# A change to a kernel

A Trainium2 kernel in Tile. Each change is traced through the code before it is run; then its result is given, and at the end why.

## The inputs

From the reference program:

~~~python
kernel_name = 'mk_conv_attn_hybrid_d4_conv_nchw128_0f295e'
~~~

The reference program's inputs, by name, type and shape:

~~~text
x: float32 [16, 128, 28, 28]
L0_conv_W: float32 [128, 128, 3, 3]
L1_conv_w1: float32 [128, 128, 3, 3]
L1_conv_w2: float32 [128, 128, 3, 3]
L1_conv_gamma1: float32 [128]
L1_conv_beta1: float32 [128]
L1_conv_mean1: float32 [128]
L1_conv_var1: float32 [128]
L1_conv_gamma2: float32 [128]
L1_conv_beta2: float32 [128]
L1_conv_mean2: float32 [128]
L1_conv_var2: float32 [128]
L2_attn_W: float32 [128, 128]
L2_attn_v: float32 [128]
L2_ffn_router_w: float32 [128, 8]
L2_ffn_router_b: float32 [8]
L2_ffn_expert_w: float32 [8, 128, 128]
L2_ffn_expert_b: float32 [8, 128]
L3_attn_W: float32 [384, 128]
L3_attn_b: float32 [384]
L3_ffn_sigma: float32 [16]
L3_ffn_phi: float32 [4096, 16]
L3_ffn_M_u: float32 [4, 3, 128, 128]
L3_ffn_M_phi_plus: float32 [4, 16, 128, 128]
L3_ffn_M_phi_minus: float32 [4, 16, 128, 128]
L3_ffn_log_weights: float32 [4]
L3_ffn_gumbel: float32 [4]
~~~

## The kernel

This version passes the check below. Parts that the changes do not touch are left out, as marked.

~~~python
from contextlib import ExitStack
import concourse.bass as bass
import concourse.tile as tile
from concourse import bass_isa, mybir
from concourse._compat import with_exitstack
from concourse.masks import make_identity
F32 = mybir.dt.float32
U8 = mybir.dt.uint8
AF = mybir.ActivationFunctionType
ALU = mybir.AluOpType
AX = mybir.AxisListType
PSUM = bass.MemoryType.PSUM
B, C, HW = 16, 128, 28
T = HW * HW
P = 128
PR, PC = 2 * HW + 4, HW + 2
OR = 2 * HW + 2
ROWS = [0, 14, 29, 43]
NCK = 14 * HW
TAPS = [(dy, dx) for dy in range(3) for dx in range(3)]
ACT_TAPS = [0, 2, 6, 8]
MAX_TAPS = [(1,), (3, 4), (5, 7)]
KINDS = [("a", 0), ("m", (1,)), ("a", 2), ("m", (3, 4)), ("a", 6), ("m", (5, 7)), ("a", 8)]
# ... lines 24 to 31 stand in the diff
NS = 4
NAR = 3
class Steps:
    def __init__(self, *gens):
        self.gens = [g for g in gens if g is not None]
    def step(self, n=1):
        while n and self.gens:
            try:
                next(self.gens[0])
                n -= 1
            except StopIteration:
                self.gens.pop(0)
    def drain(self):
        while self.gens:
            self.step()
def bc(ap, axis, n):
    ap = ap.unsqueeze(axis)
    return ap.to_broadcast([n if i == axis else s for i, s in enumerate(ap.shape)])
def rows_of(ap, n):
    return ap.unsqueeze(0).to_broadcast([n, ap.shape[0]])
@with_exitstack
def kernel_body(ctx: ExitStack, tc: tile.TileContext, a: dict, out: bass.AP):
    nc = tc.nc
    keep = ctx.enter_context(tc.tile_pool(name="keep", bufs=1))
    ident = keep.tile([P, P], F32, name="ident")
    make_identity(nc, ident)
    ones = keep.tile([P, P], F32, name="ones")
    nc.vector.memset(ones, 1.0)
    mhalf = keep.tile([P, NK], F32, name="mhalf")
    nc.vector.memset(mhalf, -0.5)
    levels = keep.tile([P, B, T], U8, name="levels")
    conv_layers(tc, a, levels, ident, ones, mhalf)
    token_layers(tc, a, out, levels, ident, ones, mhalf)
def rsqrt(nc, out, x, eps, mhalf):
    nc.vector.tensor_scalar(out, x, eps, None, ALU.add)
    nc.gpsimd.tensor_tensor(out, out, mhalf, ALU.pow)
@with_exitstack
def conv_layers(ctx, tc, a, levels, ident, ones, mhalf):
    nc = tc.nc
    const = ctx.enter_context(tc.tile_pool(name="a_const", bufs=1))
    xpool = ctx.enter_context(tc.tile_pool(name="a_x", bufs=2))
    small = ctx.enter_context(tc.tile_pool(name="a_small", bufs=2))
    abspool = ctx.enter_context(tc.tile_pool(name="a_abs", bufs=8))
    maxpool = ctx.enter_context(tc.tile_pool(name="a_max", bufs=8))
    ypool = ctx.enter_context(tc.tile_pool(name="a_y", bufs=3))
    psacc = ctx.enter_context(tc.tile_pool(name="a_acc", bufs=1, space=PSUM))
    psm = ctx.enter_context(tc.tile_pool(name="a_psm", bufs=4, space=PSUM))
    NP = B // 2
    def load_x(p):
        x = xpool.tile([P, 2, T], F32, tag="x", name=f"x{p}")
# ... lines 82 to 84 left out
    w0 = const.tile([P, 9, P], F32, name="w0")
    nc.scalar.dma_start(w0, a["L0_conv_W"])
    wq = {}
    for name in ("L1_conv_w1", "L1_conv_w2"):
        wq[name] = const.tile([P, 9, P], F32, name=name)
        nc.scalar.dma_start(wq[name], a[name])
    bnp = const.tile([P, 8], F32, name="bnp")
    for i, name in enumerate(("gamma1", "beta1", "mean1", "var1", "gamma2", "beta2", "mean2", "var2")):
        nc.sync.dma_start(bnp[:, i : i + 1], a["L1_conv_" + name].unsqueeze(1))
    sel = {}
    for name, factor in (("a", -1.0), ("m", -2.0)):
        sel[name] = const.tile([P, 63], F32, name="sel_" + name)
        nc.vector.memset(sel[name], 0.0)
        nc.vector.memset(sel[name][:, 31:32], factor)
    grp = const.tile([P, P], F32, name="grp")
    nc.gpsimd.memset(grp, 0.25)
    g3 = grp.rearrange("p (g c) -> p g c", c=4)
    nc.gpsimd.affine_select(out=g3, in_=g3, pattern=[[-4, 32], [0, 4]], base=0, channel_multiplier=1,
                            compare_op=ALU.is_ge, fill=0.0)
    nc.gpsimd.affine_select(out=g3, in_=g3, pattern=[[4, 32], [0, 4]], base=3, channel_multiplier=-1,
                            compare_op=ALU.is_ge, fill=0.0)
    pads = [const.tile([P, PR, PC], F32, name=f"pad{i}") for i in range(2)]
    x1p = const.tile([P, PR, PC], F32, name="x1p")
    q1p = const.tile([P, PR, PC], F32, name="q1p")
    for t in (*pads, x1p, q1p):
        nc.vector.memset(t, 0.0)
    nw0 = const.tile([P, 9, P], F32, name="nw0")
    nc.scalar.mul(nw0, w0, -1.0)
    wsum = const.tile([P, P], F32, name="wsum")
    flat = [k for ks in MAX_TAPS for k in ks]
    nc.vector.tensor_tensor(wsum, w0[:, flat[0], :], w0[:, flat[1], :], ALU.add)
    for k in flat[2:]:
        nc.vector.tensor_tensor(wsum, wsum, w0[:, k, :], ALU.add)
    sw_ps = psm.tile([P, 512], F32, tag="psm", name="sw_ps")
    nc.tensor.matmul(sw_ps[:, :1], wsum, ones[:, :1], start=True, stop=True)
    sw = const.tile([P, 1], F32, name="sw")
    nc.vector.tensor_copy(sw, sw_ps[:, :1])
    def quantized_weights():
        for name, w in wq.items():
            nc.scalar.activation(w, w, AF.Tanh)
            mx = small.tile([P, 1], F32, tag="mx", name="mx_" + name)
            nc.vector.tensor_reduce(mx, w.rearrange("p k f -> p (k f)"), AX.X, ALU.max, apply_absolute_value=True)
# ... lines 127 to 137 left out
    def norms():
        for i, unit in ((0, NLEV), (1, NLEV * NLEV)):
# ... lines 140 to 143 left out
            bias = const.tile([P, 1], F32, name=f"bias{i}")
# ... lines 145 to 151 left out
    def group_norm(p):
        x, pad = xs[p], pads[p % 2]
        stats = small.tile([P, 2, 2, 6], F32, tag="stats", name=f"stats{p}")
        mv = small.tile([P, 2, 2], F32, tag="mv", name=f"mv{p}")
        for im in range(2):
            for h in range(2):
                nc.vector.bn_stats(stats[:, im, h, :], x[:, im, h * NCK : (h + 1) * NCK])
            nc.vector.bn_aggr(mv[:, im, :], stats[:, im])
        yield
        ps = psm.tile([P, 512], F32, tag="psm", name=f"gm_ps{p}")
        nc.tensor.matmul(ps[:, :2], grp, mv[:, :, 0], start=True, stop=True)
        gm = small.tile([P, 2], F32, tag="gm", name=f"gm{p}")
        nc.vector.tensor_copy(gm, ps[:, :2])
        dev = small.tile([P, 2], F32, tag="dev", name=f"dev{p}")
        nc.vector.tensor_tensor(dev, mv[:, :, 0], gm, ALU.subtract)
        nc.vector.tensor_tensor(dev, dev, dev, ALU.mult)
        nc.vector.tensor_tensor(dev, dev, mv[:, :, 1], ALU.add)
        yield
        ps = psm.tile([P, 512], F32, tag="psm", name=f"gv_ps{p}")
        nc.tensor.matmul(ps[:, :2], grp, dev, start=True, stop=True)
        rstd = small.tile([P, 2], F32, tag="rstd", name=f"rstd{p}")
        rsqrt(nc, rstd, ps[:, :2], 1e-5, mhalf[:, :2])
        yield
        for im in range(2):
            nc.vector.tensor_scalar(
                inner(pad, im), x[:, im, :].rearrange("p (h w) -> p h w", w=HW),
                gm[:, im : im + 1], rstd[:, im : im + 1], ALU.subtract, ALU.mult,
            )
            yield
    def window(t, tap, row, n):
        dy, dx = TAPS[tap]
        return t[:, row + dy : row + dy + n, dx : dx + HW]
    def l1_distances(p, background):
        pad = pads[p % 2]
        accs = [psacc.tile([P, 512], F32, tag=f"acc{c}", name=f"acc{p}_{c}") for c in range(4)]
        for i, k in enumerate(flat):
            for c in range(4):
                nc.tensor.matmul(accs[c][:, :NCK], ones, window(pad, k, ROWS[c], 14), start=i == 0, stop=False)
        for m in range(32):
            for kind, taps in KINDS:
                made = []
                for j in range(4):
                    f = 32 * j + m
                    if kind == "a":
                        d = abspool.tile([P, OR, HW], F32, tag="abs", name=f"abs{p}_{f}_{taps}")
                        nc.scalar.activation(d, window(pad, taps, 0, OR), AF.Abs, bias=nw0[:, taps, f : f + 1])
                    else:
                        d = maxpool.tile([P, OR, HW], F32, tag="max", name=f"max{p}_{f}_{taps[0]}")
                        nc.vector.tensor_scalar(d, window(pad, taps[0], 0, OR), w0[:, taps[0], f : f + 1], None, ALU.max)
                        for k in taps[1:]:
                            nc.vector.scalar_tensor_tensor(
                                d, window(pad, k, 0, OR), w0[:, k, f : f + 1], d, ALU.max, ALU.add)
                    made.append(d)
# ... lines 205 to 213 left out
                background.step()
        background.drain()
        for c in range(4):
            im, r = divmod(ROWS[c], 29)
            nc.vector.scalar_tensor_tensor(
                inner(x1p, im)[:, r : r + 14, :], accs[c][:, :NCK].rearrange("p (h w) -> p h w", w=HW), sw,
                xs[p][:, im, r * HW : r * HW + NCK].rearrange("p (h w) -> p h w", w=HW), ALU.add, ALU.add,
            )
    def conv(src, w, c):
        ps = psm.tile([P, 512], F32, tag="psm", name="conv_ps")
        for i, k in enumerate(CONV_TAPS):
            nc.tensor.matmul(ps[:, :NCK], w[:, k, :], window(src, k, ROWS[c], 14),
                             start=i == 0, stop=i == len(CONV_TAPS) - 1)
        return ps
    def quantized_convs(p):
        for c in range(4):
            im, r = divmod(ROWS[c], 29)
            ps = conv(x1p, wq["L1_conv_w1"], c)
            y = ypool.tile([P, 14, HW], F32, tag="y", name=f"y1_{p}_{c}")
            yf = y.rearrange("p h w -> p (h w)")
            nc.scalar.activation(yf, ps[:, :NCK], AF.Relu, bias=bn[0][1], scale=bn[0][0])
            nc.vector.tensor_scalar(yf, yf, 1.0, NLEV, ALU.min, ALU.mult)
            nc.vector.tensor_scalar(inner(q1p, im)[:, r : r + 14, :], y, MAGIC, MAGIC, ALU.add, ALU.subtract)
            yield
        for c in range(4):
            im, r = divmod(ROWS[c], 29)
            ps = conv(q1p, wq["L1_conv_w2"], c)
            y = ypool.tile([P, 14, HW], F32, tag="y", name=f"y2_{p}_{c}")
            yf = y.rearrange("p h w -> p (h w)")
            nc.scalar.activation(yf, ps[:, :NCK], AF.Identity, bias=bn[1][1], scale=bn[1][0])
            nc.vector.tensor_tensor(y, y, inner(x1p, im)[:, r : r + 14, :], ALU.add)
            nc.vector.tensor_scalar(yf, yf, 0.0, 1.0, ALU.max, ALU.min)
            nc.vector.tensor_scalar(yf, yf, NLEV, MAGIC, ALU.mult, ALU.add)
            nc.vector.tensor_scalar(levels[:, 2 * p + im, r * HW : r * HW + NCK], yf, MAGIC, None, ALU.subtract)
            yield
    Steps(group_norm(0)).drain()
    for p in range(NP):
        if p + 1 < NP:
            xs[p + 1] = load_x(p + 1)
        l1_distances(p, Steps(
            *((quantized_weights(), norms()) if p == 0 else (quantized_convs(p - 1),)),
# ... lines 255 to 260 stand in the diff
    const = ctx.enter_context(tc.tile_pool(name="b_const", bufs=1))
# ... lines 262 to 268 stand in the diff
        return psm.tile([P, 512], F32, tag="psm", name=name)
    def load(name, shape, src, eng=None):
        t = const.tile(shape, F32, name=name)
        (eng or nc.sync).dma_start(t, src)
        return t
    wa = load("wa", [P, P], a["L2_attn_W"])
    vz = const.tile([P, 63], F32, name="vz")
# ... lines 276 to 282 stand in the diff
    for i in range(NT):
        nc.sync.dma_start(eb[NE * i : NE * i + NE, i, :], a["L2_ffn_expert_b"])
    wqkv = load("wqkv", [P, 3 * P], a["L3_attn_W"])
    bqk = const.tile([P, 2], F32, name="bqk")
    for i in range(2):
# ... lines 288 to 316 stand in the diff
    m_ar = const.tile([P, NAR, P], F32, name="m_ar")
    mask = const.tile([P, TH], F32, name="mask")
    def spectral_weights():
        lw = two.tile([P, NS], F32, tag="lw", name="lw")
        nc.sync.dma_start(lw, rows_of(a["L3_ffn_log_weights"], P))
        gu = two.tile([P, NS], F32, tag="gu", name="gu")
        nc.sync.dma_start(gu, rows_of(a["L3_ffn_gumbel"], P))
        sg = const.tile([P, NK], F32, name="sg")
        nc.sync.dma_start(sg, rows_of(a["L3_ffn_sigma"], P))
        quarter = const.tile([P, NK], F32, name="quarter")
        nc.vector.memset(quarter, 0.25)
        nc.gpsimd.tensor_tensor(sg, sg, quarter, ALU.pow)
        nc.vector.tensor_tensor(lw, lw, gu, ALU.add)
        s1 = two.tile([P, 1], F32, tag="s1", name="s1")
        nc.vector.tensor_reduce(s1, lw, AX.X, ALU.max)
        nc.vector.tensor_scalar(lw, lw, s1, None, ALU.subtract)
        nc.scalar.activation(lw, lw, AF.Exp)
        nc.vector.tensor_reduce(s1, lw, AX.X, ALU.add)
        nc.vector.reciprocal(s1, s1)
        soft = const.tile([P, NS], F32, name="soft")
        nc.vector.tensor_scalar(soft, lw, s1, None, ALU.mult)
        yield
        hard = const.tile([P, NS], F32, name="hard")
        nc.vector.tensor_reduce(s1, soft, AX.X, ALU.max)
        nc.vector.tensor_scalar(hard, soft, s1, None, ALU.is_equal)
        nc.vector.tensor_tensor(hard, hard, falling[:, :NS], ALU.mult)
        nc.vector.tensor_reduce(s1, hard, AX.X, ALU.max)
        nc.vector.tensor_scalar(hard, hard, s1, None, ALU.is_equal)
        w = const.tile([P, NS], F32, name="mix")
        nc.vector.tensor_tensor(w, hard, soft, ALU.subtract)
        nc.vector.tensor_tensor(w, w, soft, ALU.add)
        nc.vector.tensor_scalar(mask, ones[:, :1].to_broadcast([P, TH]), hard[:, 0:1], None, ALU.mult)
        for i in range(1, NS):
            nc.vector.tensor_scalar(mask[:, : TH >> i], mask[:, : TH >> i], hard[:, i : i + 1], None, ALU.add)
        yield
        def mixed(dst, src):
            nc.vector.tensor_scalar(dst, src[:, 0], w[:, 0:1], None, ALU.mult)
# ... lines 354 to 367 stand in the diff
                got.append(t)
            me, mo = m_even[:, k : k + 2, :], m_odd[:, k : k + 2, :]
            mixed(me, got[0])
            mixed(mo, got[1])
            yield
            s = bc(sg[:, k : k + 2], 2, P)
            dif = got[0][:, 0]
            nc.vector.tensor_tensor(dif, me, mo, ALU.subtract)
            nc.vector.tensor_tensor(me, me, mo, ALU.add)
# ... lines 377 to 492 stand in the diff
            n = min(3, NT - i0)
# ... lines 494 to 505 stand in the diff
                                               ALU.mult, ALU.add)
# ... lines 507 to 542 stand in the diff
                nc.vector.scalar_tensor_tensor(cur, pick, -2.0, cur, ALU.mult, ALU.add)
            picks.append(pick)
            yield
        nc.vector.tensor_tensor(den, den, r1, ALU.add)
# ... lines 547 to 656 stand in the diff
                s = 2 + par - j
                nc.tensor.matmul(acc[par][:, :TH], m_ar[:, j, :], ut[:, s : s + 2 * TH - 1 : 2],
                                 start=j == 0, stop=False)
            yield
        jobs = [(k, odd, par) for k in range(NK) for odd in range(2) for par in range(2)]
        def mix(job, u):
            k, odd, par = job
            to = par ^ odd
# ... lines 665 to 688 stand in the diff
            nc.vector.tensor_tensor(s, s, tt[:, par : par + 2 * TH - 1 : 2], ALU.add)
        nc.sync.dma_start(out[b], y)
        yield
    Steps(head(0)).drain()
    for b in range(B):
        prev = b - 1
        scores(
            b,
            Steps(attend(prev) if b else None),
            Steps(
                *((experts(prev), linear_attention(prev), spectral(prev)) if b else (spectral_weights(), bands())),
                head(b + 1) if b + 1 < B else None,
# ... lines 701 to 703 left out
def _laid_out(inputs):
    import numpy as np
    got = {k: np.asarray(v) for k, v in inputs.items()}
    got["x"] = got["x"].reshape(B, C, T)
    for name in ("L0_conv_W", "L1_conv_w1", "L1_conv_w2"):
        got[name] = got[name].transpose(1, 2, 3, 0).reshape(P, 9, P)
    got["L2_attn_W"] = got["L2_attn_W"].T
    got["L3_attn_W"] = got["L3_attn_W"].T
    phi = got["L3_ffn_phi"][:T].reshape(TH, 2, NK).transpose(1, 2, 0).reshape(2 * NK, TH)
    got["L3_ffn_phi"] = np.concatenate([np.zeros((2 * NK, HB - 1), phi.dtype), phi], axis=1)
    return {k: np.ascontiguousarray(v) for k, v in got.items()}
def kernel(**inputs):
    import concourse.bacc as _bacc
    from concourse.bass_utils import run_bass_kernel_spmd as _run
# ... lines 718 to 724 left out
    out = nc.dram_tensor("out_0_dram", (B, C, T), F32, kind="ExternalOutput").ap()
# ... lines 726 to 729 left out
~~~

## The check

Each version is built for the chip and then run in the instruction-level simulator with its race detector on. The run must end, and the outputs must be finite and agree with the reference within bounds. A version can fail by a data race, a semaphore race, a deadlock, NaN or inf, wrong values, a read of memory that it has not written, or a refusal by the build. The simulator fills memory that was never written with NaN and refuses most reads of bytes that still belong to an earlier tile. Tile gives a tile its slot at its first write; tiles of one tag take their slots in the order in which the code first writes them, while other ready work may be reordered; a deadlock over slots is found when the kernel is built. The race detector takes semaphore waits and drains, with what follows from them, as order. Queue order serves between TensorE's matmuls and transposes, except in the row-tile case below; on another engine it does not order a compute instruction's write after an earlier compute instruction's read, whatever the distance. It also counts as data races, when nothing orders them, two engines on one PSUM bank and 32-partition quadrant, reads included; two matmuls from different row tiles of one tiling mode into one bank and quadrant; and two Pool instructions in which different Q7 cores both read or both write the same 16 partitions, the cores being counted from each operand's start partition. A wait on an engine's compute instruction covers its earlier compute instructions. Most reads of SBUF or PSUM bytes last written under another tensor's name are refused, padding included.

## Change 1, to the kernel above

~~~diff
--- before.py
+++ after.py
@@ -24,8 +24,11 @@
 CONV_TAPS = [1, 2, 3, 4, 5, 6, 7]
 MAGIC = 12582912.0
 NLEV = 15.0
-TB, NT = 112, 7
-HB, NH = 98, 4
+TB, NT, Q = 112, 7, 28
+TW = NT * P
+HB = 98
+WIN = T // 2 + 2
+SPAN = T // 2 + TB
 TH = T // 2
 NE = 8
 NK = 16
@@ -255,6 +258,12 @@
             group_norm(p + 1) if p + 1 < NP else None,
         ))
     Steps(quantized_convs(NP - 1)).drain()
+def blk(ap, i):
+    return ap[:, i * P : (i + 1) * P]
+def cols(ap, lo, n):
+    return ap[:, lo // Q * 32 : (lo + n) // Q * 32].rearrange("p (n c) -> p n c", c=32)[:, :, :Q]
+def in_rows(ap):
+    return ap.rearrange("p (n c) -> p n c", c=Q)
 @with_exitstack
 def token_layers(ctx, tc, a, out, levels, ident, ones, mhalf):
     nc = tc.nc
@@ -262,7 +271,8 @@
     one = ctx.enter_context(tc.tile_pool(name="b_one", bufs=1))
     two = ctx.enter_context(tc.tile_pool(name="b_two", bufs=2))
     three = ctx.enter_context(tc.tile_pool(name="b_three", bufs=3))
-    pss = ctx.enter_context(tc.tile_pool(name="b_pss", bufs=1, space=PSUM))
+    ring = ctx.enter_context(tc.tile_pool(name="b_ring", bufs=5))
+    pss = ctx.enter_context(tc.tile_pool(name="b_pss", bufs=2, space=PSUM))
     psacc = ctx.enter_context(tc.tile_pool(name="b_psacc", bufs=2, space=PSUM))
     psm = ctx.enter_context(tc.tile_pool(name="b_psm", bufs=4, space=PSUM))
     def ps(name):
@@ -276,7 +286,7 @@
     nc.vector.memset(vz, 0.0)
     nc.sync.dma_start(vz[:, 31:32], a["L2_attn_v"].unsqueeze(1))
     rw = load("rw", [P, NE], a["L2_ffn_router_w"])
-    rb = load("rb", [TB, NE], rows_of(a["L2_ffn_router_b"], TB))
+    rb = load("rb", [P, NE], rows_of(a["L2_ffn_router_b"], P))
     ew = load("ew", [P, NE, P], a["L2_ffn_expert_w"].rearrange("e d c -> d e c"))
     eb = const.tile([P, NT, P], F32, name="eb")
     nc.vector.memset(eb, 0.0)
@@ -288,29 +298,54 @@
         nc.sync.dma_start(bqk[:, i : i + 1], a["L3_attn_b"][i * P : (i + 1) * P].unsqueeze(1))
     bqk1 = const.tile([P, 2], F32, name="bqk1")
     nc.vector.tensor_scalar(bqk1, bqk, 1.0, None, ALU.add)
-    bv = load("bv", [TB, P], rows_of(a["L3_attn_b"][2 * P : 3 * P], TB))
-    causal = const.tile([TB, TB], F32, name="causal")
+    bv = load("bv", [P, P], rows_of(a["L3_attn_b"][2 * P : 3 * P], P))
+    causal = const.tile([P, P], F32, name="causal")
     nc.gpsimd.memset(causal, 1.0)
-    nc.gpsimd.affine_select(out=causal, in_=causal, pattern=[[1, TB]], base=0, channel_multiplier=-1,
+    nc.gpsimd.affine_select(out=causal, in_=causal, pattern=[[1, P]], base=0, channel_multiplier=-1,
                             compare_op=ALU.is_ge, fill=0.0)
     falling = const.tile([P, NE], F32, name="falling")
     for e in range(NE):
         nc.vector.memset(falling[:, e : e + 1], float(NE - e))
-    band = const.tile([HB, 2 * NK, TH], F32, name="band")
-    flip = const.tile([HB, HB], F32, name="flip")
+    picks_tokens = const.tile([P, TB], F32, name="picks_tokens")
+    nc.vector.tensor_copy(picks_tokens.rearrange("p (q c) -> p q c", c=Q),
+                          ident.rearrange("p (q c) -> p q c", c=32)[:, :, :Q])
+    held = const.tile([P, 1], F32, name="held")
+    nc.vector.tensor_reduce(held, picks_tokens, AX.X, ALU.add)
+    nowhere = const.tile([P, 1], F32, name="nowhere")
+    nc.vector.tensor_scalar(nowhere, held, 1.0, 1e30, ALU.subtract, ALU.mult)
+    nc.vector.tensor_scalar(bv, bv, held, None, ALU.mult)
+    near = const.tile([P, SPAN], F32, name="near")
+    far = const.tile([P, SPAN], F32, name="far")
+    nc.gpsimd.memset(near, 0.0)
+    nc.gpsimd.memset(far, 0.0)
+    for q in range(4):
+        rows = slice(32 * q, 32 * q + 32)
+        for t, sign, base, op, fill in (
+            (near, 1, 0, ALU.not_equal, 0.5), (near, -1, 1, ALU.is_gt, 1.0),
+            (far, 1, -T // 2, ALU.not_equal, 0.5), (far, 1, -T // 2, ALU.is_ge, 1.0),
+        ):
+            nc.gpsimd.affine_select(out=t[rows], in_=t[rows], pattern=[[sign, SPAN]], base=base - sign * Q * q,
+                                    channel_multiplier=-sign, compare_op=op, fill=fill)
+    nc.vector.tensor_tensor(near, near, far, ALU.mult)
+    nc.vector.tensor_scalar(near, near, held, None, ALU.mult)
+    band = const.tile([P, 2 * NK, TH], F32, name="band")
+    flip = const.tile([P, P], F32, name="flip")
     nc.gpsimd.memset(flip, 0.0)
-    nc.gpsimd.affine_select(out=flip, in_=flip, pattern=[[1, HB]], base=1 - HB, channel_multiplier=1,
+    nc.gpsimd.affine_select(out=flip, in_=flip, pattern=[[1, P]], base=1 - P, channel_multiplier=1,
                             compare_op=ALU.not_equal, fill=1.0)
     def bands():
         phi = a["L3_ffn_phi"]
         row = phi.shape[1]
+        low = P - HB
         for r in range(0, 2 * NK, 2):
-            t = two.tile([HB, 2, TH], F32, tag="mload", name=f"band_in{r}")
-            nc.sync.dma_start(t, bass.AP(phi.tensor, r * row, [[1, HB], [row, 2], [1, TH]]))
+            t = ring.tile([P, 2, TH], F32, tag="th", name=f"band_in{r}")
+            nc.gpsimd.memset(t[:low, :, :low], 0.0)
+            nc.sync.dma_start(t[:low, :, low:], bass.AP(phi.tensor, r * row, [[1, low], [row, 2], [1, TH - low]]))
+            nc.sync.dma_start(t[low:], bass.AP(phi.tensor, r * row, [[1, HB], [row, 2], [1, TH]]))
             for k in range(2):
                 q = ps(f"band{r}")
-                nc.tensor.matmul(q[:HB, :TH], flip, t[:, k, :], start=True, stop=True)
-                nc.scalar.copy(band[:, r + k, :], q[:HB, :TH])
+                nc.tensor.matmul(q[:, :TH], flip, t[:, k, :], start=True, stop=True)
+                nc.scalar.copy(band[:, r + k, :], q[:, :TH])
             yield
     m_even = const.tile([P, NK, P], F32, name="m_even")
     m_odd = const.tile([P, NK, P], F32, name="m_odd")
@@ -354,14 +389,14 @@
             for i in range(1, NS):
                 nc.vector.scalar_tensor_tensor(dst, src[:, i], w[:, i : i + 1], dst, ALU.mult, ALU.add)
         for j in range(NAR):
-            t = two.tile([P, NS, 2, P], F32, tag="mload", name=f"m_ar{j}")
+            t = ring.tile([P, NS, 2, P], F32, tag="th", name=f"m_ar{j}")
             nc.sync.dma_start(t[:, :, 0, :], a["L3_ffn_M_u"][:, j].rearrange("s d e -> d s e"))
             mixed(m_ar[:, j, :], t[:, :, 0, :])
         yield
         for k in range(0, NK, 2):
             got = []
             for name in ("plus", "minus"):
-                t = two.tile([P, NS, 2, P], F32, tag="mload", name=f"m_{name}{k}")
+                t = ring.tile([P, NS, 2, P], F32, tag="th", name=f"m_{name}{k}")
                 for i in range(NS):
                     nc.sync.dma_start(
                         t[:, i], a["L3_ffn_M_phi_" + name][i, k : k + 2].rearrange("k d e -> d k e"))
@@ -377,116 +412,146 @@
             nc.vector.tensor_tensor(me, me, s, ALU.mult)
             nc.vector.tensor_tensor(mo, dif, s, ALU.mult)
             yield
+    n1s = [const.tile([P, NT, P + 1], F32, name=f"n1_{i}") for i in range(2)]
+    for t in n1s:
+        nc.vector.memset(t[:, :, P : P + 1], 1.0)
+    vx = const.tile([P, NT, P + 1], F32, name="vx")
+    nc.vector.tensor_copy(vx[:, :, P : P + 1], bc(held, 1, NT))
+    ut = const.tile([P, 2 + 8 * P], F32, name="ut")
+    nc.gpsimd.memset(ut, 0.0)
+    sc = const.tile([P, NT, TW], F32, name="sc")
+    nc.gpsimd.memset(sc, 0.0)
+    xc, n2t, n3t, qt, kt = (const.tile([P, TW], F32, name=name) for name in ("xc", "n2t", "n3t", "qt", "kt"))
+    for t in (xc, n2t, n3t, qt, kt):
+        nc.gpsimd.memset(t, 0.0)
     def layer_norm(dst, t, eps, name):
-        stats = two.tile([TB, NT, 6], F32, tag="ln_stats", name="st_" + name)
-        mv = two.tile([TB, NT, 2], F32, tag="ln_mv", name="mv_" + name)
+        stats = two.tile([P, NT, 6], F32, tag="ln_stats", name="st_" + name)
+        mv = two.tile([P, NT, 2], F32, tag="ln_mv", name="mv_" + name)
         for i in range(NT):
             nc.vector.bn_stats(stats[:, i, :], t[:, i, :])
             nc.vector.bn_aggr(mv[:, i, :], stats[:, i, :])
-        yield
-        rstd = two.tile([TB, NT], F32, tag="ln_rstd", name="rs_" + name)
-        rsqrt(nc, rstd, mv[:, :, 1], eps, mhalf[:TB, :NT])
+        rstd = two.tile([P, NT], F32, tag="ln_rstd", name="rs_" + name)
+        rsqrt(nc, rstd, mv[:, :, 1], eps, mhalf[:, :NT])
+        yield
         yield
         for i in range(NT):
             nc.vector.tensor_scalar(dst[:, i, :], t[:, i, :], mv[:, i, 0:1], rstd[:, i : i + 1],
                                     ALU.subtract, ALU.mult)
         yield
+    def later(jobs, lag):
+        for s in range(len(jobs) + lag):
+            if s < len(jobs):
+                jobs[s][0]()
+            if s >= lag:
+                jobs[s - lag][1]()
+            yield
     def to_channels(dst, t, name):
+        jobs = []
         for i0 in range(0, NT, 4):
             n = min(4, NT - i0)
-            q = ps("tc_" + name)
-            for i in range(n):
-                nc.tensor.transpose(q[:, i * TB : (i + 1) * TB], t[:, i0 + i, :P], ident[:TB, :TB])
-            nc.scalar.copy(dst[:, i0 * TB : (i0 + n) * TB], q[:, : n * TB])
-            yield
+            def first(i0=i0, n=n, got={}):
+                q = got[i0] = ps("tc_" + name)
+                for i in range(n):
+                    nc.tensor.transpose(q[:, i * TB : (i + 1) * TB], t[:, i0 + i, :P], picks_tokens)
+            def second(i0=i0, n=n, got=first.__defaults__[2]):
+                nc.scalar.copy(dst(i0 * TB, n * TB), in_rows(got[i0][:, : n * TB]))
+            jobs.append((first, second))
+        yield from later(jobs, 2)
     def to_tokens(dst, t, name):
+        jobs = []
         for i0 in range(0, NT, 4):
             n = min(4, NT - i0)
-            q = ps("tt_" + name)
-            for i in range(n):
-                nc.tensor.transpose(q[:TB, i * P : (i + 1) * P], t[:, (i0 + i) * TB : (i0 + i + 1) * TB], ident)
-            nc.scalar.copy(dst[:, i0 : i0 + n, :P], q[:TB, : n * P].rearrange("p (n c) -> p n c", c=P))
-            yield
+            def first(i0=i0, n=n, got={}):
+                q = got[i0] = ps("tt_" + name)
+                for i in range(n):
+                    nc.tensor.transpose(q[:, i * P : (i + 1) * P], blk(t, i0 + i), ident)
+            def second(i0=i0, n=n, got=first.__defaults__[2]):
+                nc.scalar.copy(dst[:, i0 : i0 + n, :P], got[i0][:, : n * P].rearrange("p (n c) -> p n c", c=P))
+            jobs.append((first, second))
+        yield from later(jobs, 2)
     state = {}
     def head(b):
-        xc = one.tile([P, T], F32, tag="xc", name=f"xc{b}")
-        nc.vector.tensor_scalar(xc, levels[:, b, :], 1.0 / NLEV, None, ALU.mult)
-        t = two.tile([TB, NT, P], F32, tag="t", name=f"t{b}")
+        nc.vector.tensor_scalar(cols(xc, 0, T), in_rows(levels[:, b, :]), 1.0 / NLEV, None, ALU.mult)
+        t = two.tile([P, NT, P], F32, tag="t", name=f"t{b}")
         yield from to_tokens(t, xc, f"x{b}")
-        n1 = two.tile([TB, NT, P + 1], F32, tag="n1", name=f"n1_{b}")
-        nc.vector.memset(n1[:, :, P : P + 1], 1.0)
+        n1 = n1s[b % 2]
         yield from layer_norm(n1[:, :, :P], t, 1e-5, f"a{b}")
-        n1t = one.tile([P, T], F32, tag="xc", name=f"n1t{b}")
-        yield from to_channels(n1t, n1, f"n1{b}")
-        wi = two.tile([P, T], F32, tag="wi", name=f"wi{b}")
+        n1t = one.tile([P, T], F32, tag="n1t", name=f"n1t{b}")
+        yield from to_channels(lambda lo, n: in_rows(n1t[:, lo : lo + n]), n1, f"n1{b}")
+        wi = two.tile([P, T + SPAN], F32, tag="wi", name=f"wi{b}")
         for h in range(2):
             q = ps(f"wi{b}")
             nc.tensor.matmul(q[:, :TH], wa, n1t[:, h * TH : (h + 1) * TH], start=True, stop=True)
+            yield
+            yield
             nc.scalar.copy(wi[:, h * TH : (h + 1) * TH], q[:, :TH])
-            yield
+        nc.vector.tensor_copy(wi[:, T:], wi[:, :SPAN])
         state[b] = t, n1, wi
     def scores(b, first, rest):
         wi = state[b][2]
-        units = sum(28 * (2 if NT - ib > 4 else 1) for ib in range(NT))
-        done = 0
-        sc = None
         for ib in range(NT):
-            n = (NT - ib) * TB
-            nch = 2 if n > 512 else 1
-            w = n // nch
-            sp = pss.tile([P, 2, 512], F32, tag="sp", name=f"sp{b}_{ib}")
-            for m in range(32):
-                js = [j for j in range(4) if 32 * j + m < TB]
-                for c in range(nch):
-                    lo = ib * TB + c * w
-                    th = three.tile([P, 4, 448], F32, tag="th", name=f"th{b}_{ib}_{m}_{c}", bufs=4)
-                    for k, j in enumerate(js):
-                        i = ib * TB + 32 * j + m
-                        nc.vector.tensor_scalar(th[:, k, :w], wi[:, lo : lo + w], wi[:, i : i + 1], None, ALU.add)
-                    nc.scalar.activation(th[:, : len(js), :w], th[:, : len(js), :w], AF.Tanh)
-                    for k, j in enumerate(js):
-                        nc.tensor.matmul(
-                            sp[32 * j : 32 * j + 32, c, :w], vz[:, 31 - m : 63 - m], th[:, k, :w],
-                            start=m == 0, stop=m == (15 if j == 3 else 31),
-                        )
-                    done += 1
-                    if first.gens:
-                        first.step()
-                    elif done % 2:
-                        rest.step()
+            sp = pss.tile([P, 512], F32, tag="sp", name=f"sp{b}_{ib}")
+            units = [(0, (0, 1), SPAN + 2), (0, (2, 3), SPAN + 2)] + [(m, (0, 1, 2, 3), WIN) for m in range(1, Q)]
+            for n, (m, js, w) in enumerate(units):
+                th = ring.tile([P, 4, WIN], F32, tag="th", name=f"th{b}_{ib}_{n}")
+                if m == 0:
+                    th = th.rearrange("p a b -> p (a b)")[:, : 2 * w].rearrange("p (a b) -> p a b", b=w)
+                for k, j in enumerate(js):
+                    i = ib * TB + Q * j + m
+                    lo = i if m else ib * TB
+                    nc.vector.tensor_scalar(th[:, k, :], wi[:, lo : lo + w], wi[:, i : i + 1], None, ALU.add)
+                nc.scalar.activation(th, th, AF.Tanh)
+                for k, j in enumerate(js):
+                    lo = Q * j + m if m else 0
+                    nc.tensor.matmul(
+                        sp[32 * j : 32 * j + 32, lo : lo + w], vz[:, 31 - m : 63 - m], th[:, k, :],
+                        start=m == 0, stop=m == Q - 1, skip_group_check=True,
+                    )
+                if first.gens:
+                    first.step(2)
+                else:
+                    rest.step()
             first.drain()
-            if sc is None:
-                sc = one.tile([TB, NT, T], F32, tag="sc", name=f"sc{b}")
-            for c in range(nch):
-                lo = ib * TB + c * w
-                nc.vector.tensor_copy(sc[:, ib, lo : lo + w], sp[:TB, c, :w])
-            for j0 in range(ib + 1, NT, 4):
-                nb = min(4, NT - j0)
-                q = ps(f"mir{b}")
-                for k in range(nb):
-                    nc.tensor.transpose(q[:TB, k * TB : (k + 1) * TB],
-                                        sc[:, ib, (j0 + k) * TB : (j0 + k + 1) * TB], ident[:TB, :TB])
-                nc.vector.tensor_copy(sc[:, j0 : j0 + nb, ib * TB : (ib + 1) * TB],
-                                      q[:TB, : nb * TB].rearrange("p (n c) -> p n c", c=TB))
+            lo = ib * TB
+            n = min(SPAN, T - lo)
+            row = sc[:, ib, :]
+            nc.vector.tensor_tensor(cols(row, lo, n), in_rows(sp[:, :n]), in_rows(near[:, :n]), ALU.mult)
+            if n < SPAN:
+                nc.vector.tensor_tensor(cols(row, 0, SPAN - n), in_rows(sp[:, n:SPAN]), in_rows(near[:, n:]), ALU.mult)
         rest.drain()
-        state[b] = *state[b][:2], sc
+    def mirrored(jobs, name):
+        def first(n0, got={}):
+            q = got[n0] = ps(f"mir_{name}")
+            for k, (r, c, _) in enumerate(jobs[n0 : n0 + 4]):
+                nc.tensor.transpose(q[:, k * TB : (k + 1) * TB], blk(sc[:, r, :], c), picks_tokens)
+        def second(n0, got=first.__defaults__[0]):
+            for k, (r, c, adds) in enumerate(jobs[n0 : n0 + 4]):
+                d, s = cols(sc[:, c, :], r * TB, TB), in_rows(got[n0][:, k * TB : (k + 1) * TB])
+                if adds:
+                    nc.vector.tensor_tensor(d[:adds], d[:adds], s[:adds], ALU.add)
+                else:
+                    nc.vector.tensor_copy(d, s)
+        yield from later([(lambda n0=n0: first(n0), lambda n0=n0: second(n0)) for n0 in range(0, len(jobs), 4)], 2)
     def attend(b):
-        t, n1, sc = state[b]
-        mx = two.tile([TB, NT], F32, tag="mx", name=f"mx{b}")
+        t, n1 = state[b][:2]
+        yield from mirrored([(r, r, P) for r in range(NT)] + [(r, (r + 4) % NT, P // 2) for r in range(NT)], f"a{b}")
+        yield from mirrored([(r, (r + d) % NT, 0) for d in (1, 2, 3) for r in range(NT)], f"b{b}")
+        mx = two.tile([P, NT], F32, tag="mx", name=f"mx{b}")
         for i in range(NT):
-            nc.vector.tensor_reduce(mx[:, i : i + 1], sc[:, i, :], AX.X, ALU.max)
-            yield
-        dg = one.tile([TB, NT, TB], F32, tag="dg", name=f"dg{b}")
-        nc.vector.tensor_tensor(dg, bc(ident[:TB, :TB], 1, NT), bc(mx, 2, TB), ALU.mult)
+            nc.vector.tensor_reduce(mx[:, i : i + 1], cols(sc[:, i, :], 0, T), AX.XY, ALU.max)
+            yield
+        dg = one.tile([P, NT, P], F32, tag="dg", name=f"dg{b}")
+        nc.vector.tensor_tensor(dg[:, :, :TB], bc(picks_tokens, 1, NT), bc(mx, 2, TB), ALU.mult)
         yield
         for i0 in range(0, NT, 4):
             n = min(4, NT - i0)
             q = ps(f"mb{b}")
-            nc.tensor.matmul(q[:TB, : n * TB], ones[:TB, :TB], dg[:, i0 : i0 + n, :], start=True, stop=True)
+            nc.tensor.matmul(q[:, : n * TB], ones, dg[:, i0 : i0 + n, :TB], start=True, stop=True)
+            yield
             for k in range(NT):
-                s = sc[:, k, i0 * TB : (i0 + n) * TB]
-                nc.vector.tensor_tensor(s, s, q[:TB, : n * TB], ALU.subtract)
-                nc.scalar.activation(s, s, AF.Exp)
+                s = cols(sc[:, k, :], i0 * TB, n * TB)
+                nc.vector.tensor_tensor(s, s, in_rows(q[:, : n * TB]), ALU.subtract)
+                nc.scalar.activation(s, s, AF.Exp, bias=nowhere)
                 if k % 2:
                     yield
         for i0 in range(0, NT, 3):
@@ -494,12 +559,11 @@
             q = ps(f"av{b}")
             for i in range(n):
                 for k in range(NT):
-                    nc.tensor.matmul(q[:TB, i * (P + 1) : (i + 1) * (P + 1)],
-                                     sc[:, k, (i0 + i) * TB : (i0 + i + 1) * TB], n1[:, k, :],
+                    nc.tensor.matmul(q[:, i * (P + 1) : (i + 1) * (P + 1)], blk(sc[:, k, :], i0 + i), n1[:, k, :],
                                      start=k == 0, stop=k == NT - 1)
                 yield
-            qv = q[:TB, : n * (P + 1)].rearrange("p (n c) -> p n c", c=P + 1)
-            rd = two.tile([TB, 3], F32, tag="rd", name=f"rd{b}_{i0}")
+            qv = q[:, : n * (P + 1)].rearrange("p (n c) -> p n c", c=P + 1)
+            rd = two.tile([P, 3], F32, tag="rd", name=f"rd{b}_{i0}")
             nc.vector.reciprocal(rd[:, :n], qv[:, :, P])
             for i in range(n):
                 nc.vector.scalar_tensor_tensor(t[:, i0 + i, :], qv[:, i, :P], rd[:, i : i + 1], t[:, i0 + i, :],
@@ -507,36 +571,36 @@
             yield
     def experts(b):
         t = state[b][0]
-        n2 = one.tile([TB, NT, P], F32, tag="ln", name=f"n2_{b}")
+        n2 = one.tile([P, NT, P], F32, tag="ln", name=f"n2_{b}")
         yield from layer_norm(n2, t, 1e-5, f"f{b}")
-        n2t = one.tile([P, T], F32, tag="lnt", name=f"n2t{b}")
-        yield from to_channels(n2t, n2, f"n2{b}")
+        yield from to_channels(lambda lo, n: cols(n2t, lo, n), n2, f"n2{b}")
         q = ps(f"lg{b}")
         for i in range(NT):
-            nc.tensor.matmul(q[:TB, i * NE : (i + 1) * NE], n2t[:, i * TB : (i + 1) * TB], rw, start=True, stop=True)
-        pr = one.tile([TB, NT, NE], F32, tag="pr", name=f"pr{b}")
-        nc.vector.tensor_tensor(pr, q[:TB, : NT * NE].rearrange("p (n e) -> p n e", e=NE), bc(rb, 1, NT), ALU.add)
-        yield
-        r1 = one.tile([TB, NT], F32, tag="r1", name=f"r1_{b}")
+            nc.tensor.matmul(q[:, i * NE : (i + 1) * NE], blk(n2t, i), rw, start=True, stop=True)
+        yield
+        pr = one.tile([P, NT, NE], F32, tag="pr", name=f"pr{b}")
+        nc.vector.tensor_tensor(pr, q[:, : NT * NE].rearrange("p (n e) -> p n e", e=NE), bc(rb, 1, NT), ALU.add)
+        r1 = one.tile([P, NT], F32, tag="r1", name=f"r1_{b}")
         nc.vector.tensor_reduce(r1, pr, AX.X, ALU.max)
         nc.vector.tensor_tensor(pr, pr, bc(r1, 2, NE), ALU.subtract)
         nc.scalar.activation(pr, pr, AF.Exp)
+        yield
         nc.vector.tensor_reduce(r1, pr, AX.X, ALU.add)
         nc.vector.reciprocal(r1, r1)
         nc.vector.tensor_tensor(pr, pr, bc(r1, 2, NE), ALU.mult)
         yield
-        fall = bc(falling[:TB, :], 1, NT)
-        cur = one.tile([TB, NT, NE], F32, tag="cur", name=f"cur{b}")
+        fall = bc(falling, 1, NT)
+        cur = one.tile([P, NT, NE], F32, tag="cur", name=f"cur{b}")
         nc.vector.tensor_copy(cur, pr)
         picks = []
-        den = one.tile([TB, NT], F32, tag="den", name=f"den{b}")
+        den = one.tile([P, NT], F32, tag="den", name=f"den{b}")
         for k in range(2):
-            pick = one.tile([TB, NT, NE], F32, tag=f"pick{k}", name=f"pick{k}_{b}")
+            pick = one.tile([P, NT, NE], F32, tag=f"pick{k}", name=f"pick{k}_{b}")
             top = den if k == 0 else r1
             nc.vector.tensor_reduce(top, cur, AX.X, ALU.max)
             nc.vector.tensor_tensor(pick, cur, bc(top, 2, NE), ALU.is_equal)
             nc.vector.tensor_tensor(pick, pick, fall, ALU.mult)
-            r2 = one.tile([TB, NT], F32, tag="r2", name=f"r2_{b}_{k}")
+            r2 = one.tile([P, NT], F32, tag="r2", name=f"r2_{b}_{k}")
             nc.vector.tensor_reduce(r2, pick, AX.X, ALU.max)
             nc.vector.tensor_tensor(pick, pick, bc(r2, 2, NE), ALU.is_equal)
             if k == 0:
@@ -547,110 +611,107 @@
         nc.vector.reciprocal(den, den)
         nc.vector.tensor_tensor(picks[0], picks[0], picks[1], ALU.add)
         nc.vector.tensor_tensor(pr, pr, bc(den, 2, NE), ALU.mult)
-        gate = one.tile([TB, P], F32, tag="gate", name=f"gate{b}")
+        gate = one.tile([P, P], F32, tag="gate", name=f"gate{b}")
         nc.vector.memset(gate, 0.0)
         g3 = gate[:, : NT * NE].rearrange("p (n e) -> p n e", e=NE)
         nc.vector.tensor_tensor(g3, pr, picks[0], ALU.mult)
         yield
         q = ps(f"gt{b}")
-        nc.tensor.transpose(q[:, :TB], gate, ident[:TB, :TB])
-        gt = one.tile([P, TB], F32, tag="gt", name=f"gt{b}")
-        nc.scalar.copy(gt, q[:, :TB])
+        nc.tensor.transpose(q[:, :P], gate, ident)
+        yield
+        gt = one.tile([P, P], F32, tag="gt", name=f"gt{b}")
+        nc.scalar.copy(gt, q[:, :P])
         yield
         for i in range(NT):
             q = ps(f"eb{b}")
-            nc.tensor.matmul(q[:TB, :P], gt, eb[:, i, :], start=True, stop=True)
-            nc.vector.tensor_tensor(t[:, i, :], t[:, i, :], q[:TB, :P], ALU.add)
-            yield
+            nc.tensor.matmul(q[:, :P], gt, eb[:, i, :], start=True, stop=True)
+            qs = []
             for h in range(2):
-                q = ps(f"ex{b}")
-                nc.tensor.matmul(q[:TB, :], n2t[:, i * TB : (i + 1) * TB], ew[:, 4 * h : 4 * h + 4, :],
-                                 start=True, stop=True)
+                qs.append(ps(f"ex{b}"))
+                nc.tensor.matmul(qs[h], blk(n2t, i), ew[:, 4 * h : 4 * h + 4, :], start=True, stop=True)
+            yield
+            nc.vector.tensor_tensor(t[:, i, :], t[:, i, :], q[:, :P], ALU.add)
+            for h in range(2):
                 for e in range(4):
                     g = i * NE + 4 * h + e
-                    nc.vector.scalar_tensor_tensor(t[:, i, :], q[:TB, e * P : (e + 1) * P], gate[:, g : g + 1],
+                    nc.vector.scalar_tensor_tensor(t[:, i, :], qs[h][:, e * P : (e + 1) * P], gate[:, g : g + 1],
                                                    t[:, i, :], ALU.mult, ALU.add)
                 yield
     def linear_attention(b):
         t = state[b][0]
-        n3 = one.tile([TB, NT, P], F32, tag="ln", name=f"n3_{b}")
+        n3 = one.tile([P, NT, P], F32, tag="ln", name=f"n3_{b}")
         yield from layer_norm(n3, t, 1e-5, f"l{b}")
-        n3t = one.tile([P, T], F32, tag="lnt", name=f"n3t{b}")
-        yield from to_channels(n3t, n3, f"n3{b}")
-        qk = []
-        for i in range(2):
-            d = one.tile([P, T], F32, tag=f"qk{i}", name=f"qk{i}_{b}")
+        yield from to_channels(lambda lo, n: cols(n3t, lo, n), n3, f"n3{b}")
+        for i, d in ((0, qt), (1, kt)):
             for h in range(2):
                 q = ps(f"qk{b}")
-                nc.tensor.matmul(q[:, :TH], wqkv[:, i * P : (i + 1) * P], n3t[:, h * TH : (h + 1) * TH],
+                nc.tensor.matmul(q[:, :TH], wqkv[:, i * P : (i + 1) * P], cols(n3t, h * TH, TH),
                                  start=True, stop=True)
-                s = d[:, h * TH : (h + 1) * TH]
-                nc.vector.tensor_scalar(s, q[:, :TH], bqk[:, i : i + 1], 0.0, ALU.add, ALU.min)
+                yield
+                s, z = cols(d, h * TH, TH), in_rows(q[:, :TH])
+                nc.vector.tensor_scalar(s, z, bqk[:, i : i + 1], 0.0, ALU.add, ALU.min)
                 nc.scalar.activation(s, s, AF.Exp)
-                nc.vector.scalar_tensor_tensor(s, q[:, :TH], bqk1[:, i : i + 1], s, ALU.add, ALU.max)
                 yield
-            qk.append(d)
-        qt, kt = qk
-        vx = one.tile([TB, NT, P + 1], F32, tag="vx", name=f"vx{b}")
-        nc.vector.memset(vx[:, :, P : P + 1], 1.0)
+                nc.vector.scalar_tensor_tensor(s, z, bqk1[:, i : i + 1], s, ALU.add, ALU.max)
         for i0 in range(0, NT, 4):
             n = min(4, NT - i0)
             q = ps(f"v{b}")
             for i in range(n):
-                nc.tensor.matmul(q[:TB, i * P : (i + 1) * P], n3t[:, (i0 + i) * TB : (i0 + i + 1) * TB],
-                                 wqkv[:, 2 * P :], start=True, stop=True)
-            nc.vector.tensor_tensor(vx[:, i0 : i0 + n, :P], q[:TB, : n * P].rearrange("p (n c) -> p n c", c=P),
-                                    bc(bv, 1, n), ALU.add)
-            yield
-        kk = one.tile([TB, NT, P], F32, tag="ln", name=f"kk{b}")
+                nc.tensor.matmul(q[:, i * P : (i + 1) * P], blk(n3t, i0 + i), wqkv[:, 2 * P :],
+                                 start=True, stop=True)
+            yield
+            nc.vector.scalar_tensor_tensor(vx[:, i0 : i0 + n, :P], q[:, : n * P].rearrange("p (n c) -> p n c", c=P),
+                                           held, bc(bv, 1, n), ALU.mult, ALU.add)
+            yield
+        kk = one.tile([P, NT, P], F32, tag="ln", name=f"kk{b}")
         yield from to_tokens(kk, kt, f"k{b}")
-        at = one.tile([TB, NT, TB], F32, tag="dg", name=f"at{b}")
+        at = one.tile([P, NT, P], F32, tag="dg", name=f"at{b}")
         for i0 in range(0, NT, 4):
             n = min(4, NT - i0)
             q = ps(f"at{b}")
             for i in range(n):
-                cols = slice((i0 + i) * TB, (i0 + i + 1) * TB)
-                nc.tensor.matmul(q[:TB, i * TB : (i + 1) * TB], kt[:, cols], qt[:, cols], start=True, stop=True)
-            nc.vector.tensor_tensor(at[:, i0 : i0 + n, :], q[:TB, : n * TB].rearrange("p (n c) -> p n c", c=TB),
+                nc.tensor.matmul(q[:, i * P : (i + 1) * P], blk(kt, i0 + i), blk(qt, i0 + i),
+                                 start=True, stop=True)
+            yield
+            nc.vector.tensor_tensor(at[:, i0 : i0 + n, :], q[:, : n * P].rearrange("p (n c) -> p n c", c=P),
                                     bc(causal, 1, n), ALU.mult)
             yield
         kv = None
         for i in range(NT):
             q = ps(f"nu{b}")
-            nc.tensor.matmul(q[:TB, : P + 1], at[:, i, :], vx[:, i, :], start=True, stop=kv is None)
+            nc.tensor.matmul(q[:, : P + 1], at[:, i, :], vx[:, i, :], start=True, stop=kv is None)
             if kv is not None:
-                nc.tensor.matmul(q[:TB, : P + 1], qt[:, i * TB : (i + 1) * TB], kv, start=False, stop=True)
-            rd = two.tile([TB, 1], F32, tag="rd1", name=f"rd1_{b}_{i}")
-            nc.vector.tensor_scalar(rd, q[:TB, P : P + 1], 1e-6, None, ALU.add)
-            nc.vector.reciprocal(rd, rd)
-            nc.vector.scalar_tensor_tensor(t[:, i, :], q[:TB, :P], rd, t[:, i, :], ALU.mult, ALU.add)
+                nc.tensor.matmul(q[:, : P + 1], blk(qt, i), kv, start=False, stop=True)
             if i + 1 < NT:
-                q = ps(f"kv{b}")
-                nc.tensor.matmul(q[:, : P + 1], kk[:, i, :], vx[:, i, :], start=True, stop=True)
+                q2 = ps(f"kv{b}")
+                nc.tensor.matmul(q2[:, : P + 1], kk[:, i, :], vx[:, i, :], start=True, stop=True)
+            yield
+            if i + 1 < NT:
                 new = two.tile([P, P + 1], F32, tag="kv", name=f"kv{b}_{i}")
                 if kv is None:
-                    nc.vector.tensor_copy(new, q[:, : P + 1])
+                    nc.vector.tensor_copy(new, q2[:, : P + 1])
                 else:
-                    nc.vector.tensor_tensor(new, q[:, : P + 1], kv, ALU.add)
+                    nc.vector.tensor_tensor(new, q2[:, : P + 1], kv, ALU.add)
                 kv = new
-            yield
+            rd = two.tile([P, 1], F32, tag="rd1", name=f"rd1_{b}_{i}")
+            nc.vector.tensor_scalar(rd, q[:, P : P + 1], 1e-6, None, ALU.add)
+            nc.vector.reciprocal(rd, rd)
+            nc.vector.scalar_tensor_tensor(t[:, i, :], q[:, :P], rd, t[:, i, :], ALU.mult, ALU.add)
     def spectral(b):
         t = state[b][0]
-        n4 = one.tile([TB, NT, P], F32, tag="ln", name=f"n4_{b}")
+        n4 = one.tile([P, NT, P], F32, tag="ln", name=f"n4_{b}")
         yield from layer_norm(n4, t, 1e-5, f"s{b}")
-        ut = one.tile([P, T + 2], F32, tag="qk1", name=f"ut{b}")
-        nc.vector.memset(ut[:, 0:2], 0.0)
-        yield from to_channels(ut[:, 2:], n4, f"n4{b}")
-        tt = one.tile([P, T], F32, tag="lnt", name=f"tt{b}")
-        yield from to_channels(tt, t, f"t3{b}")
-        up = one.tile([HB, 2, NH, P], F32, tag="up", name=f"up{b}")
+        yield from to_channels(lambda lo, n: in_rows(ut[:, 2 + lo : 2 + lo + n]), n4, f"n4{b}")
+        tt = one.tile([P, T], F32, tag="tt", name=f"tt{b}")
+        yield from to_channels(lambda lo, n: in_rows(tt[:, lo : lo + n]), t, f"t3{b}")
+        up = one.tile([P, 2, 4, P], F32, tag="up", name=f"up{b}")
         for par in range(2):
             q = ps(f"up{b}")
-            for i in range(NH):
-                s = 2 + par + 2 * HB * i
-                nc.tensor.transpose(q[:HB, i * P : (i + 1) * P], ut[:, s : s + 2 * HB - 1 : 2], ident)
-            nc.scalar.copy(up[:, par], q[:HB, :].rearrange("p (n c) -> p n c", c=P))
-            yield
+            for i in range(4):
+                s = 2 + par + 2 * P * i
+                nc.tensor.transpose(q[:, i * P : (i + 1) * P], ut[:, s : s + 2 * P - 1 : 2], ident)
+            yield
+            nc.scalar.copy(up[:, par], q.rearrange("p (n c) -> p n c", c=P))
         acc = [psacc.tile([P, 512], F32, tag="acc", name=f"acc{b}_{par}") for par in range(2)]
         for par in range(2):
             for j in range(NAR):
@@ -665,24 +726,25 @@
             lag = odd and par
             nc.tensor.matmul(acc[to][:, lag:TH], (m_odd if odd else m_even)[:, k, :], u[:, : TH - lag],
                              start=False, stop=k == NK - 1 and odd == 1)
-        held = {}
+        held_ = {}
         for n in range(len(jobs) + 2):
             if n < len(jobs):
                 k, odd, par = jobs[n]
                 q = ps(f"u{b}")
-                for i in range(NH):
-                    nc.tensor.matmul(q[:, HB * i : TH], up[:, par, i, :], band[:, odd * NK + k, : TH - HB * i],
-                                     start=i == 0, stop=i == NH - 1)
+                for i in range(4):
+                    w = TH - P * i
+                    nc.tensor.matmul(q[:, P * i : TH], up[:, par, i, :], band[:, odd * NK + k, :w],
+                                     start=i == 0, stop=i == 3)
             if 2 <= n:
-                mix(jobs[n - 2], held.pop(n - 2)[1])
+                mix(jobs[n - 2], held_.pop(n - 2)[1])
             if 1 <= n <= len(jobs):
                 u = three.tile([P, TH], F32, tag="u", name=f"u{b}_{n - 1}")
-                nc.scalar.copy(u, held[n - 1][0][:, :TH])
-                held[n - 1] = None, u
+                nc.scalar.copy(u, held_[n - 1][0][:, :TH])
+                held_[n - 1] = None, u
             if n < len(jobs):
-                held[n] = q, None
-            yield
-        y = one.tile([P, T], F32, tag="qk0", name=f"y{b}")
+                held_[n] = q, None
+            yield
+        y = one.tile([P, T], F32, tag="y", name=f"y{b}")
         for par in range(2):
             s = y[:, par : par + 2 * TH - 1 : 2]
             nc.vector.tensor_tensor(s, acc[par][:, :TH], mask, ALU.mult)
~~~

### Trace

1. Hunks in diff order.
 - Constants: Q=28, TW=896, WIN=394, SPAN=504. NH goes; HB stays 98.
 - Helpers blk, cols and in_rows are added: 28 tokens sit in each 32-wide quadrant.
 - Pools: a new `b_ring` has bufs=5; `b_pss` goes from 1 to 2.
 - rb, bv, causal, band and flip grow to 128 partitions. picks_tokens, held, nowhere, near and far are new.
 - `band_in` and the spectral loads move from tag "mload" in `two` to tag "th" in `ring`.
 - New constants: two n1, vx, ut, sc `[P, NT, TW]`, and xc, n2t, n3t, qt, kt, each `[P, TW]`.
 - to_channels and to_tokens are split into issue and evacuate stages.
 - wi grows to `[P, T + SPAN]`. scores uses a circular half window, and mirrored fills the rest in attend.
 - experts, linear_attention and spectral use 128 partitions. Tags n1t, tt and y are in `one`.

2. PSUM. Each tile is `[P, 512]` fp32, or 2048 bytes, which is one bank. Old: pss holds `[P, 2, 512]`, two banks, times 1; psacc 2; psm 4; total 8. New: `sp` is one bank times 2, psacc 2, psm 4, total 8. The Trainium skill gives 8 banks per partition. `pss = ... bufs=2, space=PSUM` with `sp = pss.tile([P, 512]` closes it.

3. Do the windows fit? At m=0 w=506, and two rows need 1012 elements of the 4*394=1576 in th. For m≥1, `lo = Q * j + m` peaks at 84+27=111, and 111+394=505 columns ≤ 512. The wi read peaks at ib=6, i=672+111=783, end 1177; the m=0 read ends at 672+506=1178. Both are ≤ 1288. `wi[:, T:]` is copied from `wi[:, :SPAN]` under the same name. A middle trip, ib=3, m=14, j=2, gives i=406, end 800, and output columns 70 to 464. No overrun.

4. Accumulation bits. At m=0 each j writes one matmul with start over its own 32-partition quadrant, columns 0 to 506, before m=1. By the Trainium skill's PSUM page, the clear covers bank times written quadrant, so j=1 does not clear j=0. Later trips have start=False and reach column 505, inside the 506 already written. `start=m == 0` with distinct `32 * j` closes this.

5. spectral shapes. For i=3, `w = TH - P * i` = 8 columns, output 384 to 392. ut reads peak at s=2+1+768=771 with span 255, end 1026, equal to the width `2 + 8 * P`. Columns from 786 on are zero from `nc.gpsimd.memset(ut, 0.0)`, so no unwritten bytes are met.

6. Padding rows. xc, n2t, n3t, qt, kt and sc are memset before use, and cols writes only 28 of each 32. Thus to_tokens yields zero rows at 28 to 31 of each quadrant; layer_norm there gives variance 0 plus eps, finite. dg and at share tag "dg"; dg writes `[:, :, :TB]` and reads only that, while at writes all 128 columns it reads. No stale read appears.

7. sc crosses iterations. scores(b) calls `first.drain()` before its first write to sc, so attend(b-1) has been emitted completely. Tile then orders the overwrite after its reads. sc is no longer kept in state, and attend(b-1) reads the constant directly. This closes.

8. SBUF space. This growth is large: sc, five padded tiles, two n1, vx and ut are permanent, while in the old code several shared tags. Do they all fit? Bytes per partition, 4-byte elements.
 keep: ident 512, ones 512, mhalf 64, levels 12544. Sum 13632.
 b_const, first part: wa 512, vz 252, rw 32, rb 32, ew 4096, eb 3584, wqkv 1536, bqk and bqk1 16, bv 512, causal 512, falling 32. Sum 11116.
 b_const, second part: picks_tokens 448, held and nowhere 8, near and far 4032, band 32*392*4=50176, flip 512, m_even and m_odd 16384, m_ar 1536, mask 1568, small spectral tiles 176. Sum 74840, running 85956.
 b_const, new tail: n1s 2*3612=7224, vx 3612, ut 4104, sc 7*896*4=25088, five tiles 5*3584=17920. Sum 57948. b_const total 143904.

9. The remaining pools.
 one: n1t 3136, dg 3584, ln 3584, pr 224, r1 28, cur 224, den 28, two picks 448, r2 28, gate 512, gt 512, tt 3136, up 4096, y 3136. Sum 22676.
 two, one buffer: lw, gu and s1 36, the three ln tags 252, t 3584, wi 1288*4=5152, mx 28, rd 12, kv 516, rd1 4. Sum 9584, times 2 = 19168.
 three: u 1568*3=4704.
 ring: the largest tile of tag "th" is 4*394*4=6304 (against 4096 and 3136), times 5 = 31520.
 Total: 13632+143904+22676+19168+4704+31520 = 235604, before rounding to 32 bytes.

10. The limit. The Trainium skill's SBUF page gives 224 KiB active, 229376 bytes, and about 208 KiB usable after the descriptor scratch, 212992 bytes. 235604 exceeds the second by 22612 and the first by 6228. Is the counting method sound? Applied to the old code it gives: keep 13632; b_const 81284 (no new masks, flip 392, causal 448); one 50872 (xc 3136, sc 21952, dg 3136, ln 3584, lnt 3136, qk0 3136, qk1 3144, vx 3612, up 4096, rest 1940); two 15276*2=30552, with mload 4096 and n1 3612; three 4*7168+4704=33376. The passing version is consistent with the count and the limit.

11. Could some constants share a slot and save this? The const pool has bufs=1 and distinct names. The old code holds wa, rw, ew and others at once through the one helper variable `t` in `load`, so separate names take separate space. Conv pools are entered in the ExitStack of conv_layers and have closed, and are not counted. Even a reuse of far (2016) and the setup tiles would not recover 22612 bytes.

12. Remaining place: `nc.tensor.transpose(..., picks_tokens)` uses a 128 by 112 selection in place of a square identity. Arithmetically it gives in.T times the selection, 112 columns, as the output slice expects. The Trainium skill does not say whether the builder wants a square operand; it is not needed for the verdict.

13. Weighing. Windows, banks, accumulation bits and padding hold. The SBUF total exceeds the usable space by about 22 KiB on every schedule, and is met while building, before anything runs. The forecast is a refusal by the build for lack of SBUF space.

Verdict before the run: the build refuses it (chance of passing: 4 in 100).

### Result

The version was refused by the build.

~~~text
ValueError: Not enough space for pool "b_ring" with 30.78125 kb per partition, max_allocated=0 in MemoryType.SB. There was 8 kb per partition left
  Pool allocated at kernel.py:274
  line 789, in kernel: kernel_body(tc, args, out)
~~~

## Trying a fix

Steps 8 to 10 found this fault. Step 9 counts 31520 bytes for `b_ring`, the message's 30.78125 kb; with 8 kb left, 23328 bytes are missing. The padded constants and the five ring slots exceed the space. A repair must share slots between tiles never live together.

~~~diff
--- before.py
+++ after.py
@@ -272,5 +272,5 @@
     two = ctx.enter_context(tc.tile_pool(name="b_two", bufs=2))
     three = ctx.enter_context(tc.tile_pool(name="b_three", bufs=3))
-    ring = ctx.enter_context(tc.tile_pool(name="b_ring", bufs=5))
+    ring = ctx.enter_context(tc.tile_pool(name="b_ring", bufs=4))
     pss = ctx.enter_context(tc.tile_pool(name="b_pss", bufs=2, space=PSUM))
     psacc = ctx.enter_context(tc.tile_pool(name="b_psacc", bufs=2, space=PSUM))
@@ -316,5 +316,5 @@
     nc.vector.tensor_scalar(bv, bv, held, None, ALU.mult)
     near = const.tile([P, SPAN], F32, name="near")
-    far = const.tile([P, SPAN], F32, name="far")
+    far = one.tile([P, SPAN], F32, tag="dg", name="far")
     nc.gpsimd.memset(near, 0.0)
     nc.gpsimd.memset(far, 0.0)
@@ -422,6 +422,7 @@
     sc = const.tile([P, NT, TW], F32, name="sc")
     nc.gpsimd.memset(sc, 0.0)
-    xc, n2t, n3t, qt, kt = (const.tile([P, TW], F32, name=name) for name in ("xc", "n2t", "n3t", "qt", "kt"))
-    for t in (xc, n2t, n3t, qt, kt):
+    xc, qt, kt = (const.tile([P, TW], F32, name=name) for name in ("xc", "qt", "kt"))
+    n2t = n3t = xc
+    for t in (xc, qt, kt):
         nc.gpsimd.memset(t, 0.0)
     def layer_norm(dst, t, eps, name):
@@ -703,7 +704,7 @@
         yield from layer_norm(n4, t, 1e-5, f"s{b}")
         yield from to_channels(lambda lo, n: in_rows(ut[:, 2 + lo : 2 + lo + n]), n4, f"n4{b}")
-        tt = one.tile([P, T], F32, tag="tt", name=f"tt{b}")
+        tt = one.tile([P, T], F32, tag="n1t", name=f"tt{b}")
         yield from to_channels(lambda lo, n: in_rows(tt[:, lo : lo + n]), t, f"t3{b}")
-        up = one.tile([P, 2, 4, P], F32, tag="up", name=f"up{b}")
+        up = one.tile([P, 2, 4, P], F32, tag="ln", name=f"up{b}")
         for par in range(2):
             q = ps(f"up{b}")
@@ -745,5 +746,5 @@
                 held_[n] = q, None
             yield
-        y = one.tile([P, T], F32, tag="y", name=f"y{b}")
+        y = one.tile([P, T], F32, tag="dg", name=f"y{b}")
         for par in range(2):
             s = y[:, par : par + 2 * TH - 1 : 2]
~~~

One padded tile for `xc`, `n2t` and `n3t` saves 7168 bytes, `tt` and `y` 3136 each, `up` 3584, `far` 2016, so 27232 bytes stand before a ring of 25216. The sharers follow one another in `rest`, and the shared pads stay zero. Fewer slots add waits but no circular one. Hidden risks are the 128 by 112 `picks_tokens` in `transpose`, and `affine_select` on `t[rows]` after a full Pool memset, which moves the Q7 cores. Chance of passing: 62 in 100.

The patched version stopped with an error in the simulator.

~~~text
ValueError: I-46687: in transpose mode, the moving operand (rhs / identity) has 112 elements per partition, fewer than its 128 partitions. The simulator supports that only with bfloat16 data and 128 partitions in it and in out, the one case measured on a chip; otherwise give it as many elements per partition as partitions
~~~

### A second try, on top of the first

The space fault is gone; the run reaches one it hid. The message refuses `nc.tensor.transpose` whose identity has 112 elements for 128 partitions: that is `picks_tokens`, `[P, TB]` in fp32, passed in `to_channels` and `mirrored`. Change 1 replaced `ident[:TB, :TB]` there. A plain matmul with start and stop gives in.T times the selection without transpose mode. It sums over all partitions, so the padding must be finite. It is not: query columns 28 to 31 of each quadrant of `sc` stay zero, so `qv[:, :, P]` is 0, its reciprocal inf, and 0 times inf puts NaN into the pad rows of `t`. A floor of 1e-30 cures that; real sums are at least about 1. As a precaution, the memsets of `near` and `far` leave Pool, since `t[rows]` is served by other cores.

~~~diff
--- before.py
+++ after.py
@@ -317,6 +317,6 @@
     near = const.tile([P, SPAN], F32, name="near")
     far = one.tile([P, SPAN], F32, tag="dg", name="far")
-    nc.gpsimd.memset(near, 0.0)
-    nc.gpsimd.memset(far, 0.0)
+    nc.vector.memset(near, 0.0)
+    nc.vector.memset(far, 0.0)
     for q in range(4):
         rows = slice(32 * q, 32 * q + 32)
@@ -454,5 +454,5 @@
                 q = got[i0] = ps("tc_" + name)
                 for i in range(n):
-                    nc.tensor.transpose(q[:, i * TB : (i + 1) * TB], t[:, i0 + i, :P], picks_tokens)
+                    nc.tensor.matmul(q[:, i * TB : (i + 1) * TB], t[:, i0 + i, :P], picks_tokens, start=True, stop=True)
             def second(i0=i0, n=n, got=first.__defaults__[2]):
                 nc.scalar.copy(dst(i0 * TB, n * TB), in_rows(got[i0][:, : n * TB]))
@@ -525,5 +525,5 @@
             q = got[n0] = ps(f"mir_{name}")
             for k, (r, c, _) in enumerate(jobs[n0 : n0 + 4]):
-                nc.tensor.transpose(q[:, k * TB : (k + 1) * TB], blk(sc[:, r, :], c), picks_tokens)
+                nc.tensor.matmul(q[:, k * TB : (k + 1) * TB], blk(sc[:, r, :], c), picks_tokens, start=True, stop=True)
         def second(n0, got=first.__defaults__[0]):
             for k, (r, c, adds) in enumerate(jobs[n0 : n0 + 4]):
@@ -566,5 +566,6 @@
             qv = q[:, : n * (P + 1)].rearrange("p (n c) -> p n c", c=P + 1)
             rd = two.tile([P, 3], F32, tag="rd", name=f"rd{b}_{i0}")
-            nc.vector.reciprocal(rd[:, :n], qv[:, :, P])
+            nc.vector.tensor_scalar(rd[:, :n], qv[:, :, P], 1e-30, None, ALU.max)
+            nc.vector.reciprocal(rd[:, :n], rd[:, :n])
             for i in range(n):
                 nc.vector.scalar_tensor_tensor(t[:, i0 + i, :], qv[:, i, :P], rd[:, i : i + 1], t[:, i0 + i, :],
~~~

Each matmul writes the same 112 columns of one bank, at most 448 per tile, and one-hot columns pick single values. With the floor, pad rows of `t` stay finite through experts and both attentions, and the linear denominator already has 1e-6 added. No slot or byte is added. What remains open is the bound on values, should fp32 matmuls round the picked data, and any race in the circular scores that the earlier stops hid. Chance of passing: 72 in 100.

The patched version passed the check.

The run confirms space, operands and values together, not on a chip. It cures the space fault. The NaN, the floor and the Pool precaution were never tested alone. "A repair must share slots" is too strong. Two ring slots save 18912 bytes and one buffer for `wi` saves 5152, together above the 23328 missing, though no run tried this. `bufs=1` for the ring alone would save 25216 bytes but is no repair: `got` holds two tiles of tag "th" at once, and the first is still used after the second is read, so the build would find a deadlock over the slot. "The sharers follow one another in `rest`" is also not exact: `far` is used in the setup, and `dg` is written in `attend`, which runs in `first`; it follows the `y` of the iteration before. Given up are the fifth ring slot, transpose mode at the two `picks_tokens` calls, and some overlap where `tt`, `up` and `y` now wait for shared slots and `n2t` and `n3t` for the one tile `xc`.

## Why change 1 failed

Two rules decide the runs. First, a pool must fit in what the earlier pools leave; this is the build's rule. Before the change, short-lived tiles shared tags such as "xc", "lnt" and "qk1", and the trace's count stayed 3276 bytes below the limit.

Second, in transpose mode the simulator wants the moving operand to hold as many elements per partition as it has partitions, outside one bfloat16 case. The square `ident[:TB, :TB]` met this; the fp32 `picks_tokens` does not. A plain matmul has no such rule, but it sums over all rows, so every pad row must be finite. The old tiles had `TB` partitions and no pad rows at all.

On a chip. The build refuses this version, so no program exists and nothing reaches a chip.

The trace in hindsight. The forecast of a refusal for space was right, and steps 8 to 10 decided it; their sums recount exactly, 235604 and the old 209716 included.

Step 13's "padding hold" is false, and step 6 stopped too early. In attend the exponential reaches `sc` through `cols(...)` alone, so the pad columns keep the 0.0 of `nc.gpsimd.memset(sc, 0.0)` and the sum that `reciprocal` inverts is 0. By the code this gives NaN in the pad rows of `t`; no run showed it. The patched version floors the sum.

Step 12 left the 128 by 112 operand open. It did not matter for the verdict, but the simulator refused it once the space was found.

To carry over. When rows are padded, follow the pad columns into each sum that is later inverted, and check that the identity of each transpose still has as many elements per partition as it has partitions, outside the bfloat16 case that the message names.
